# A change to a kernel

A Trainium2 kernel in raw Bass. Each change is traced through the code before it is run; then its result is given, and at the end why.

## The inputs

From the reference program:

~~~python
kernel_name = 'mk_hybrid_d1_jaxref_r4_d09ad8'
~~~

The reference program's inputs, by name, type and shape:

~~~text
L0_attn_a_x: float32 [8, 512, 1024]
L0_attn_a_attn_qkvw: float32 [1024, 3072]
L0_attn_a_attn_qkvb: float32 [3072]
L0_attn_a_attn_ow: float32 [1024, 1024]
L0_attn_a_attn_ob: float32 [1024]
L0_attn_b_bv_q: float32 [4, 256]
L0_attn_b_bv_k: float32 [4, 256]
L0_attn_b_bv_v: float32 [4, 256]
L0_ffn_weight: float32 [1024, 1024]
L0_ffn_bias: float32 [1024]
L0_ffn_centroids: float32 [64, 1024]
L0_ffn_assignments: int32 [1024]
~~~

## The kernel

This version passes the check below. Parts that the changes do not touch are left out, as marked.

~~~python
from contextlib import ExitStack
import concourse.bass as bass
from concourse import mybir
P = 128
ALU = mybir.AluOpType
ACT = mybir.ActivationFunctionType
AX = mybir.AxisListType
F32 = mybir.dt.float32
F16 = mybir.dt.float16
I32 = mybir.dt.int32
RMAX = bass.bass_isa.ReduceOp.max
HEADS_A = 32
# ... lines 13 to 19 left out
GH = 4
NC = 64
RING = 8
def wait(eng, sem, value):
    if not (isinstance(value, int) and value <= 0):
        eng.wait_ge(sem, value)
# ... lines 26 to 53 left out
    for half in range(2):
# ... lines 55 to 71 left out
def hybrid_layer(nc, x, qkvw, qkvb, ow, ob, bvq, bvk, bvv, fw, fb, cent, assign, out):
    B, S, H = x.shape
    C = H // P
    T = S // P
    HD = H // HEADS_A
    G = HEADS_A // GH
    assert HD * GH == P and S == 512 and H == 1024 and G == 8 and T == 4
    TOT = B * HEADS_A
    V1 = 2 * HD + 1
    wo_d = nc.dram_tensor("wo_scratch", (C, P, 2, H), F16).ap()
    hit_d = nc.dram_tensor("hit_scratch", (NC, H), F16).ap()
    ctx_d = nc.dram_tensor("ctx_scratch", (B * G, T, P, P), F32).ap()
# ... lines 84 to 89 left out
    x_t = x.rearrange("b (t p) h -> b t p h", p=P)
    out_t = out.rearrange("b (t p) h -> (b t) p h", p=P)
    ctx_t = ctx_d.rearrange("(b g) t p d -> b g t p d", g=G)
    with ExitStack() as top:
        phase_sems = []
        def sem(name):
            phase_sems.append(nc.alloc_semaphore(name=name))
            return phase_sems[-1]
# ... lines 98 to 101 left out
        def sb(stack, name, shape, dt=F32):
            return stack.enter_context(nc.sbuf_tensor(name, shape, dt))
        def ps(stack, name, shape):
            return stack.enter_context(nc.psum_tensor(name, shape, F32))
        ident = sb(top, "ident", [P, P])
        arena = sb(top, "arena", [P, 48 * H], F16)
        def part16(a, z):
            return arena[:, a * H:z * H]
# ... lines 110 to 118 stand in the diff
            BLOCKS = (("QK", 0), ("V", 0), ("QK", 1), ("V", 1), ("QK", 2), ("QK", 3))
            NB = len(BLOCKS)
            def half_of(j, i, a):
                return part16(8 * j + 4 * i + 2 * a, 8 * j + 4 * i + 2 * a + 2)
            def wqk(g, qk, a, c):
                return half_of(BLOCKS.index(("QK", g // 2)), qk, a)[:, 2 * P * c + P * (g % 2):2 * P * c + P * (g % 2) + P]
            def wv(half, a, c):
                return half_of(BLOCKS.index(("V", half)), c // 4, a)[:, S * (c % 4):S * (c % 4) + S]
# ... lines 127 to 130 left out
            with ExitStack() as p1:
# ... lines 132 to 138 left out
                xt = sb(p1, "xt", [P, 2, H])
                xnT = sb(p1, "xnT", [P, 2, 2, C, S], F16)
# ... lines 141 to 144 left out
                e32 = sb(p1, "e32", [P, 2, 2, S])
                ehi = sb(p1, "ehi", [P, 2, T, S], F16)
                elo = sb(p1, "elo", [P, 2, T, S], F16)
                stage = sb(p1, "stage", [P, 2, 512])
                nmax = sb(p1, "nmax", [P, 2, T])
                nrow = sb(p1, "nrow", [P, 2, 2, T], F16)
                zero4 = sb(p1, "zero4", [P, T])
                mxo = sb(p1, "mxo", [P, C])
                m1o, m2o, so = (sb(p1, n, [P, 1]) for n in ("m1o", "m2o", "so"))
# ... lines 154 to 162 stand in the diff
                st6 = sb(p1, "st6", [P, 2, 2, 6])
                mv = sb(p1, "mv", [P, 2, 2])
                rstd = sb(p1, "rstd", [P, 2])
# ... lines 166 to 172 stand in the diff
                ctx_v = ctx_ps[:, 0:T * V1].rearrange("p (t v) -> p t v", t=T)
                FIRST = T + 2
                x0_in = [sem(f"x0_in{t}") for t in range(FIRST)]
                stack_in = [sem(f"stack_in{i}") for i in range(2)]
                qk_out = [sem(f"qk_out{i}") for i in range(2)]
                row_in = [sem(f"row_in{i}") for i in range(2)]
                ctx_out = [sem(f"ctx_out{i}") for i in range(2)]
# ... lines 180 to 187 left out
                GROUPS = B * G
# ... lines 189 to 205 left out
                PRO = [("QK", m, qk) for m in range(2) for qk in range(2)] + [("V", 0, t, 0) for t in range(T)]
                order = list(PRO)
                fills, turns, leaves, splits = {}, {}, {}, {}
                def at(k):
                    return k // 4, k % 4
# ... lines 211 to 222 left out
                place = {u: i for i, u in enumerate(order)}
                ow_c = ow.rearrange("(c p) n -> c p n", p=P)
                fw_o = fw.rearrange("(o p) i -> o p i", p=P)
                raw = xt[:, 0]
                halves = xt[:, 1].bitcast(F16).rearrange("p (a n) -> p a n", a=2)
                bvx = xnT[:, 0, :, :, 0:P]
                OW_MAX = GH * (turn_group(B * T - 1) + 2)
                OW_SCALE = OW_MAX + C + 3
# ... lines 231 to 242 stand in the diff
                    load_at[first - 3] = n
# ... lines 244 to 269 left out
                with nc.Block() as block:
                    @block.sync
                    def _(sp):
# ... lines 273 to 304 left out
                        def out_weight(s):
# ... lines 306 to 314 left out
                            if not odd and 1 <= c <= C:
                                sp.wait_ge(wo_lo, c)
                                sp.dma_start(wo_d[c - 1], halves).then_inc(wo_out, 16)
                            if not odd and 0 <= c < C:
                                sp.wait_ge(omax_done, C)
                                wait(sp, wo_lo, c)
                                sp.dma_start(raw, ow_c[c]).then_inc(raw_in, 16)
                            c = s - WO_LOAD
                            if 0 <= c < C:
# ... lines 324 to 338 stand in the diff
                        for t in range(T):
                            sp.dma_start(x_first(t), x_t[t // T, t % T]).then_inc(x0_in[t], 16)
                        for n, (j, i) in enumerate(LOADS):
                            piece = raw_of(j, i).rearrange("p (c n) -> p c n", c=C if BLOCKS[j][0] == "QK" else C // 2)
# ... lines 343 to 366 left out
                                    context(m - 1)
# ... lines 368 to 374 stand in the diff
                            if not live(h):
                                return
                            if c == 0 and h % GH == 0:
                                pe.wait_ge(stack_in[h // GH % 2], 96 * (h // RING + 1))
                            wait(pe, ring_free, ring_max(h, c) - 1)
                            pe.matmul(ring_ps[:, ring_max(h, c) % 2, :], qs_v[0:3 * HD, h % RING, c, :],
                                      ks[0:3 * HD, h % RING, :], start=True, stop=True).then_inc(ring_full, 1)
                        def scores(h, c):
# ... lines 383 to 388 left out
                            mm = pe.matmul(st_ps[:, c // 2, c % 2, :], ks[0:3 * HD + 2, h % RING, P * c:P * c + P],
# ... lines 390 to 392 left out
                        def weighted(h, c):
# ... lines 394 to 403 left out
                            for t in range(T):
# ... lines 405 to 407 left out
                                mm = pe.matmul(ctx_v[:, t, 0:HD + 1], elo[:, h % 2, c, P * t:P * t + P],
# ... lines 409 to 412 left out
                        def unit(u, a, z):
                            if a == 0:
                                wait(pe, proj_free, place[u] - 1 if place[u] < len(PRO) else place[u])
                            if u[0] == "QK":
# ... lines 417 to 425 left out
                                for n in range(a, z):
                                    c, (wp, xp) = n // 3, ((0, 0), (0, 1), (1, 0))[n % 3]
                                    mm = pe.matmul(bank(u), wqk(g, qk, wp, c),
                                                   xnT[:, b % 2, xp, c, :], start=(n == 0), stop=(n == 23))
                            else:
# ... lines 431 to 435 left out
                                elif a == 0 and half == 0:
                                    pe.wait_ge(split_done, place["T", T * b + t, 1] + 1)
                                for n in range(a, z):
                                    c, (xp, wp) = n // 3, ((0, 0), (0, 1), (1, 0))[n % 3]
                                    mm = pe.matmul(bank(u), xnT[:, b % 2, xp, c, P * t:P * t + P],
                                                   wv(half, wp, c), start=(n == 0), stop=(n == 23))
                            if z == 24:
                                mm.then_inc(proj_full, 1)
# ... lines 444 to 461 stand in the diff
                                wait(pe, x0_lo, 2 * (t - 2) + half + 1)
                                for c in range(4):
                                    h0 = P * (4 * half + c)
                                    mm = pe.transpose(bank_first(t, half)[:, P * c:P * c + P], x_first(t)[:, h0:h0 + P], ident[:])
                                mm.then_inc(x0_turned, 1)
                        def turn(u):
# ... lines 468 to 471 left out
                            for c in range(4):
                                h0 = P * (4 * half + c)
                                mm = pe.transpose(proj_ps[:, P * c:P * c + P], xt[:, n % 2, h0:h0 + P], ident[:])
# ... lines 475 to 486 left out
                        for s in SLOTS:
                            for c in range(T):
# ... lines 489 to 493 left out
                                    weighted(s - 2, c)
# ... lines 495 to 504 stand in the diff
                            if not live(h):
# ... lines 506 to 525 left out
                        def hi_first(t):
                            for half in range(2):
                                act.wait_ge(x0_turned, 2 * t + half + 1)
                                nc.scalar.activation(xT_first(t, 0, half), bank_first(t, half).rearrange("p (c n) -> p c n", c=4),
                                                     ACT.Copy).then_inc(x0_hi, 1)
                        def normalise_x(n):
                            act.wait_ge(shift_done, n + 1)
                            nc.scalar.activation(xt[:, n % 2], xt[:, n % 2], ACT.Identity, scale=rstd[:, n % 2:n % 2 + 1],
                                                 bias=shift[:, n % 2:n % 2 + 1]).then_inc(xn_done, 1)
                        def out_weight_hi(c):
                            act.wait_ge(osc_done, 3)
# ... lines 537 to 542 stand in the diff
                                                 bias=shift[:, t % 2:t % 2 + 1]).then_inc(xn_done, 1)
                        def weight_hi(j):
                            v = BLOCKS[j][0] == "V"
                            act.wait_ge(p0_sc, 6 if v else 3)
                            for i in range(2):
                                wait(act, qkv_lo, 2 * (j - 1) + i + 1)
                                nc.scalar.activation(half_of(j, i, 0), raw_of(j, i), ACT.Copy, scale=sc[:, v:v + 1]).then_inc(qkv_hi, 1)
# ... lines 550 to 578 left out
                        for s in SLOTS:
                            for c in range(T):
# ... lines 581 to 592 left out
                                    out_weight_hi(j)
                                if c == 0 and s == WO_LOAD + 1:
# ... lines 595 to 600 stand in the diff
                            if not live(h):
                                return
                            dve.wait_ge(ring_full, ring_max(h, c) + 1)
                            dve.tensor_reduce(nmax[:, h % 2, c:c + 1], ring_ps[:, ring_max(h, c) % 2, :], AX.X, ALU.max,
                                              negate=True).then_inc(ring_free, 1)
# ... lines 606 to 656 left out
                        def out_weight_lo(c):
                            dve.wait_ge(wo_hi, c + 1)
                            dve.scalar_tensor_tensor(out=halves[:, 1], in0=raw, scalar=so[:, 0:1], in1=halves[:, 0],
                                                     op0=ALU.mult, op1=ALU.subtract).then_inc(wo_lo, 1)
                        def leave_bias(half):
                            cols = slice(S * half, S * half + S)
                            dve.wait_ge(ob_in, 16)
# ... lines 664 to 669 stand in the diff
                        def stats_first(t):
# ... lines 671 to 716 left out
                        for s in SLOTS:
                            for c in range(T):
# ... lines 719 to 735 left out
                                if c == 1 and s == WO_LOAD + 1:
# ... lines 737 to 744 stand in the diff
                            if not live(h):
                                return
                            pool.wait_ge(ehi_done, 2 * h + 2)
                            nc.gpsimd.tensor_tensor(elo[:, h % 2, 2:4, :], e32[:, 1], ehi[:, h % 2, 2:4, :],
                                                    ALU.subtract).then_inc(elo_pool, 1)
# ... lines 750 to 774 left out
                        def split(u):
                            i = place[u]
                            if u[0] == "QK":
                                m, qk = u[1], u[2]
                                src = stage[:, i % 2]
                                hi, lo = (qk_hl[:, qk, part, :] for part in range(2))
                                wait(pool, qk_out[qk], 16 * m)
                            elif u[0] == "T":
                                b, t, half = u[1] // T, u[1] % T, u[2]
                                src = stage[:, i % 2].rearrange("p (c n) -> p c n", c=4)
                                hi, lo = (xnT[:, b % 2, part, 4 * half:4 * half + 4, P * t:P * t + P] for part in range(2))
                            else:
                                b, t, half = u[1:]
                                heads = slice(16 * half, 16 * half + 16)
                                src = stage[:, i % 2].rearrange("p (h d) -> p h d", d=HD)
# ... lines 790 to 824 left out
                        for s in SLOTS:
                            for c in range(T):
# ... lines 827 to 834 left out
                                    shift_x(dev_at[s])
# ... lines 836 to 841 stand in the diff
            hit_rows = y32c[0:NC].bitcast(F16)
            centT = sb(p234, "centT", [P, 2, C, NC], F16)
            fbm = sb(p234, "fbm", [P, H])
            hits = sb(p234, "hits", [P, 2, NC])
            ones = sb(p234, "ones", [P, P])
            qsel = sb(p234, "qsel", [P, 2, B * T])
            e_w = sb(p234, "e_w", [P, 3])
            cent_scale = sb(p234, "cent_scale", [P, 1])
            mhalf = sb(p234, "mhalf2", [P, 1])
            D = H // HEADS_B
            wT = sb(p234, "wT", [P, 2, C, H], F16)
            hrow = sb(p234, "hrow", [P, H])
            vb = sb(p234, "vb", [P, H])
            cq = sb(p234, "cq", [P, C])
# ... lines 856 to 862 stand in the diff
                stgw = fw_raw
# ... lines 864 to 867 left out
                ct = sb(p2, "ct", [P, 3, H])
                cT = sb(p2, "cT", [P, 2, 2, C, P], F16)
                xb = sb(p2, "xb", [P, 4, H])
# ... lines 871 to 888 left out
                bind_in, bind, bind_sc, cq_in, first_in = (sem(n) for n in ("bind_in", "bind", "bind_sc", "cq_in", "first_in"))
                ct_in = [sem(f"ctx_in{i}") for i in range(3)]
                xb_in = [sem(f"xb_in{i}") for i in range(4)]
                x1_out = [sem(f"x1_out{i}") for i in range(4)]
                xT_out = [sem(f"xT1_out{i}") for i in range(2)]
                NT = B * T
                STEPS = range(NT + 4)
# ... lines 896 to 901 stand in the diff
                    @block.sync
                    def _(sp):
# ... lines 904 to 916 stand in the diff
                            sp.wait_ge(x1_done, 2 * n + 2)
                            sp.dma_start(x1_d[n], xb[:, n % 4]).then_inc(x1_out[n % 4], 16)
# ... lines 919 to 952 left out
                    def _(pe):
                        def turn_centroids():
                            for c in range(C):
                                mm = pe.transpose(c_ps[:, NC * c:NC * c + NC], cst[:, P * c:P * c + P], ident[0:NC, 0:NC])
                            mm.then_inc(c_turned, 1)
                        def turn_weights(k):
                            i = k - W_FIRST
# ... lines 960 to 989 stand in the diff
                            if not tile(n):
                                return
                            pe.wait_ge(xn_done, n + 1)
                            for half in range(2):
                                wait(pe, xT_lo, 2 * (n - 1) + half + 1)
                                for c in range(4):
                                    h0 = P * (4 * half + c)
                                    mm = pe.transpose(x_ps[:, half, P * c:P * c + P], xn[:, n % 2, h0:h0 + P], ident[:])
                                mm.then_inc(xT_full, 1)
                        def logits(n):
# ... lines 1000 to 1005 left out
                            for i in range(24):
                                c, (xp, wp) = i // 3, ((0, 0), (0, 1), (1, 0))[i % 3]
                                mm = pe.matmul(c_ps[:, 0:NC], xT[:, n % 2, xp, c, :], centT[:, wp, c, :], start=(i == 0), stop=(i == 23))
                            mm.then_inc(log_full, 1)
                        def ffn_early(half, a, z):
                            if a == 0:
                                pe.wait_ge(x1_done, 2 * (NT - 1) + half + 1)
                                pe.wait_ge(first_in, 32)
                                pe.wait_ge(w_lo, 2 * C)
                            for i in range(a, z):
# ... lines 1016 to 1022 stand in the diff
                            if k == NT + 1:
# ... lines 1024 to 1027 left out
                            turn_context(k + 1)
# ... lines 1029 to 1035 left out
                    def _(act):
                        def hi_centroids():
                            act.wait_ge(sc2, 3)
                            act.wait_ge(c_turned, 1)
                            nc.scalar.activation(centT[:, 0], c_ps[:, 0:C * NC].rearrange("p (c n) -> p c n", c=C), ACT.Copy,
                                                 scale=sc[:, 1:2]).then_inc(c_hi, 1)
                        def hi_weights(k):
                            i = k - 1 - W_FIRST
                            if not 0 <= i < 2 * C:
                                return
                            act.wait_ge(w_turned, i + 1)
# ... lines 1047 to 1057 stand in the diff
                            if not tile(n):
                                return
                            wait(act, log_full, n - 1)
                            wait(act, xT_out[n % 2], 16 * (n // 2))
                            for half in range(2):
                                act.wait_ge(xT_full, 2 * n + half + 1)
                                nc.scalar.activation(xT[:, n % 2, 0, 4 * half:4 * half + 4, :],
                                                     x_ps[:, half, :].rearrange("p (c n) -> p c n", c=4), ACT.Copy).then_inc(xT_hi, 1)
                        def exps(n):
                            if not tile(n):
                                return
                            i = n % 2
# ... lines 1070 to 1076 stand in the diff
                            exps(k - 3)
                            hi_context(k + 1)
# ... lines 1079 to 1081 left out
                    def _(dve):
# ... lines 1083 to 1117 left out
                        def lo_weights(k):
# ... lines 1119 to 1121 left out
                            cols = slice(512 * (i % 2), 512 * (i % 2) + 512)
                            dve.wait_ge(w_hi, i + 1)
                            dve.scalar_tensor_tensor(out=wT[:, 1, i // 2, cols], in0=t_ps[:, i % 2, :], scalar=sc[:, 2:3],
                                                     in1=wT[:, 0, i // 2, cols], op0=ALU.mult, op1=ALU.subtract).then_inc(w_lo, 1)
                        def residual(n, half):
# ... lines 1127 to 1136 stand in the diff
                            i = n % 2
                            wait(dve, xn_done, n - 1)
                            for half in range(2):
                                dve.wait_ge(x1_done, 2 * n + half + 1)
                                dve.bn_stats(st6[:, i, half, :], xb[:, n % 4, 512 * half:512 * half + 512]).then_inc(st_done, 1)
# ... lines 1142 to 1159 left out
                        def bind_step(j):
# ... lines 1161 to 1175 left out
                            else:
                                dve.tensor_scalar(hrow[:], hrow[:], s3[:, 0:1], None, ALU.mult).then_inc(bind, 1)
                        def norm(n):
# ... lines 1179 to 1181 left out
                            wait(dve, xT_full, 2 * (n - 2) + 2)
# ... lines 1183 to 1192 stand in the diff
                            if not tile(n):
                                return
                            for half in range(2):
                                dve.wait_ge(xT_hi, 2 * n + half + 1)
                                dve.tensor_tensor(xT[:, n % 2, 1, 4 * half:4 * half + 4, :], x_ps[:, half, :].rearrange("p (c n) -> p c n", c=4),
                                                  xT[:, n % 2, 0, 4 * half:4 * half + 4, :], ALU.subtract).then_inc(xT_lo, 1)
# ... lines 1199 to 1206 left out
                        def select(n):
# ... lines 1208 to 1211 left out
                            dve.tensor_scalar(thr[:, one], esum[:, one], HIT, None, ALU.mult).then_inc(thr_done, 1)
                            dve.wait_ge(thr_done, n + 1)
                            dve.tensor_scalar(hit[:, n % 2], ex[:, n % 2], thr[:, one], None, ALU.is_gt).then_inc(hit_done, 1)
                            dve.wait_ge(hit_done, n + 1)
# ... lines 1216 to 1222 stand in the diff
                            exponent(k - 3)
# ... lines 1224 to 1230 stand in the diff
                                centroid_max()
                            if k == 1:
                                centroid_scale()
# ... lines 1234 to 1247 stand in the diff
                                return
                            one = slice(n % 2, n % 2 + 1)
                            pool.wait_ge(mv_done, n + 1)
                            wait(pool, xn_done, n - 1)
# ... lines 1252 to 1258 stand in the diff
                            if k == 0:
# ... lines 1260 to 1265 left out
            with ExitStack() as p3:
# ... lines 1267 to 1332 left out
                with nc.Block() as block:
# ... lines 1334 to 1419 left out
                    def _(pe):
# ... lines 1421 to 1425 left out
                        def turn2(b, j):
# ... lines 1427 to 1437 left out
                            for c in range(4):
                                h0 = P * (4 * half + c)
                                mm = pe.transpose(s_ps[:, j % 2, P * c:P * c + P], xn2[:, t, h0:h0 + P], ident[:])
                            mm.then_inc(n_full, 1)
                        def ffn(b, u, a, z):
# ... lines 1443 to 1445 left out
                            cols = slice(512 * half, 512 * half + 512)
# ... lines 1447 to 1917 left out
def kernel(**inputs):
# ... lines 1919 to 1924 left out
    for name in _INS:
        a = _np.ascontiguousarray(inputs[name])
        arrays[f"in_{name}_dram"] = a
        args.append(nc.dram_tensor(f"in_{name}_dram", a.shape, _mybir.dt.from_np(a.dtype), kind="ExternalInput").ap())
    shape = inputs['L0_attn_a_x'].shape
    args.append(nc.dram_tensor("out_0_dram", shape, _mybir.dt.float32, kind="ExternalOutput").ap())
# ... lines 1931 to 1933 left out
~~~

## The check

Each version is built for the chip and then run in the instruction-level simulator with its race detector on. The run must end, and the outputs must be finite and agree with the reference within bounds. A version can fail by a data race, a semaphore race, a deadlock, NaN or inf, wrong values, a read of memory that it has not written, or a refusal by the build. The simulator fills memory that was never written with NaN and refuses most reads of bytes that still belong to an earlier tile.

## Change 1, to the kernel above

~~~diff
--- before.py
+++ after.py
@@ -110,9 +110,11 @@
         def part32(a, z):
             return arena[:, a * H:z * H].bitcast(F32)
         inv_o = sb(top, "inv_o", [P, 1])
+        ring_ps = ps(top, "ring_ps", [P, 2, 512])
         def wo_part(c):
             return part16(8 + 16 * (c // 4), 16 + 16 * (c // 4)).rearrange("p (a c n) -> p a c n", a=2, c=4)[:, :, c % 4]
-        kq, signs, obias, cst, asg, asgf, ct0 = (part32(a, a + 2) for a in (0, 2, 4, 6, 16, 18, 20))
+        kq, signs, obias, cst, asg, asgf, x0b = (part32(a, a + 2) for a in (0, 2, 4, 6, 16, 18, 20))
+        cT_second = part16(22, 24).rearrange("p (a c n) -> p a c n", a=2, c=C)
         cst, asg, asgf = cst[0:NC], asg[0:NC].bitcast(I32), asgf[0:NC]
         fw_raw = part32(32, 48).rearrange("p (c n) -> p c n", c=C)
         with ExitStack() as p01:
@@ -154,9 +156,10 @@
                 bvT, bvs = (sb(p1, n, [P, C]) for n in ("bvT", "bvs"))
                 ow_in = [sem(f"ow_in{i}") for i in range(2)]
                 (bvT_in, omax_done, oall_done, osc_done, wo_hi, wo_lo, bv_done, raw_in, wo_out, wo_in, ob_in, fw_in, small_in,
-                 bvx_hi, bvx_lo, bias_full, ob_done) = (sem(n) for n in (
+                 bvx_hi, bvx_lo, bias_full, ob_done, cx_in, x0b_in, cx_full, cx_hi, cx_lo, x0b_done, first_full) = (sem(n) for n in (
                     "bvT_in", "omax_done", "oall_done", "osc_done", "wo_hi", "wo_lo", "bv_done", "raw_in", "wo_out", "wo_in",
-                    "ob_in", "fw_in", "small_in", "bvx_hi", "bvx_lo", "bias_full", "ob_done"))
+                    "ob_in", "fw_in", "small_in", "bvx_hi", "bvx_lo", "bias_full", "ob_done", "cx_in", "x0b_in", "cx_full",
+                    "cx_hi", "cx_lo", "x0b_done", "first_full"))
                 sums = sb(p1, "sums", [P, 2, T, V1])
                 rsum = sb(p1, "rsum", [P, 2, T])
                 ctx = sb(p1, "ctx", [P, 2, T, P])
@@ -166,7 +169,6 @@
                 shift = sb(p1, "shift", [P, 2])
                 mhalf = sb(p1, "mhalf", [P, 1])
                 st_ps = ps(p1, "st_ps", [P, 2, 2, S])
-                ring_ps = ps(p1, "ring_ps", [P, 2, S])
                 ctx_ps = ps(p1, "ctx_ps", [P, 512])
                 proj_ps = ps(p1, "proj_ps", [P, 512])
                 qs_v = qs[:].rearrange("p r (q t) -> p r t q", t=T)
@@ -231,12 +233,17 @@
                 OW_SPLIT = OW_SCALE
                 WO_LOAD = OW_SPLIT + 2 * C + 2
                 REST = WO_LOAD + C
-                BIAS = REST + 2
-                assert WO_LOAD >= GH * (GROUPS - 4) and REST >= GH * (GROUPS - 2) and BIAS + 4 < TOT
+                CX_LOAD = WO_LOAD + 2
+                BIAS = WO_LOAD + 7
+                assert WO_LOAD >= GH * (GROUPS - 4) and REST >= GH * (GROUPS - 2) and BIAS + 6 < TOT
+                cx_turn_at = {(BIAS - 2, 2): (0, 0), (BIAS - 1, 1): (0, 1), (BIAS + 4, 3): (1, 0), (BIAS + 5, 1): (1, 1)}
+                bias_leave_at = {(BIAS + 2, 0): 0, (BIAS + 4, 1): 1}
+                cx_dst = (xnT[:, 0, :, :, P:2 * P], cT_second)
                 dead_row = max(place["QK", GROUPS - G - 1, 1], place["V", B - 2, T - 1, 1]) + 1
                 for half in range(2):
-                    for q in range(4):
-                        fills.setdefault((BIAS + 2 * half, q), []).append((("B", half), 6 * q, 6 * q + 6))
+                    for q in range(8):
+                        fills.setdefault(at(4 * BIAS + 9 * half + q), []).append((("B", half), 3 * q, 3 * q + 3))
+                        fills.setdefault(at(4 * (TOT - 2) + 8 * half + q), []).append((("O", half), 3 * q, 3 * q + 3))
                 load_at, stat_at, dev_at, xn_at = {}, {}, {}, {}
                 for n in range(FIRST, B * T):
                     first = GH * turn_group(n)
@@ -324,15 +331,22 @@
                                 sp.wait_ge(proj_full, place["V", B - 1, T - 1, 1] + 1)
                                 sp.wait_ge(wo_out, 16 * C)
                                 sp.dma_start(wo_part(c), wo_d[c]).then_inc(wo_in, 16)
+                            t = s - CX_LOAD
+                            if 0 <= t < 2:
+                                sp.wait_ge(wo_out, 16 * C)
+                                sp.wait_ge(ctx_out[0], 16 * GH)
+                                sp.wait_ge(ctx_out[1], 16 * GH)
+                                sp.dma_start(xt[:, t].rearrange("p (g d) -> p g d", d=P),
+                                             ctx_t[0, :, t].rearrange("g p d -> p g d")).then_inc(cx_in, 16)
+                            if t == 2:
+                                sp.wait_ge(proj_full, place["QK", GROUPS - 5, 1] + 1)
+                                sp.dma_start(x0b, x_t[0, 0]).then_inc(x0b_in, 16)
                             c = s - REST
                             if 0 <= c < C:
                                 sp.wait_ge(proj_full, place["QK", GROUPS - 1, 1] + 1)
                                 if c == 0:
                                     sp.dma_start(obias, ob.partition_broadcast(P)).then_inc(ob_in, 16)
                                 elif c == 1:
-                                    sp.dma_start(ct0.rearrange("p (g d) -> p g d", d=P),
-                                                 ctx_t[0, :, 0].rearrange("g p d -> p g d")).then_inc(small_in, 16)
-                                elif c == 2:
                                     sp.dma_start(cst, cent).then_inc(small_in, 16)
                                     sp.dma_start(asg, assign.partition_broadcast(NC)).then_inc(small_in, 16)
                                 sp.dma_start(fw_raw[:, c], fw_o[c]).then_inc(fw_in, 16)
@@ -368,7 +382,7 @@
                         for i in range(2):
                             sp.wait_ge(ctx_out[i], 16 * GROUPS // 2)
                         sp.wait_ge(fw_in, 16 * C)
-                        sp.wait_ge(small_in, 48)
+                        sp.wait_ge(small_in, 32)
                     @block.tensor
                     def _(pe):
                         def max_scores(h, c):
@@ -444,18 +458,42 @@
                         def bias_unit(u, a, z):
                             half = u[1]
                             if a == 0 and half == 0:
-                                pe.wait_ge(proj_free, len(order))
+                                pe.wait_ge(cx_lo, 2)
                                 pe.wait_ge(bvx_hi, 1)
                                 pe.wait_ge(bvx_lo, 1)
-                                pe.wait_ge(wo_in, 16 * C)
                             elif a == 0:
                                 pe.wait_ge(ob_done, 1)
+                            if half == 0:
+                                pe.wait_ge(wo_in, 16 * ((z + 2) // 3))
                             for n in range(a, z):
                                 c, (xp, wp) = n // 3, ((0, 0), (0, 1), (1, 0))[n % 3]
                                 mm = pe.matmul(proj_ps[:], bvx[:, xp, c, :], wo_part(c)[:, wp, S * half:S * half + S],
                                                start=(n == 0), stop=(n == 23))
                             if z == 24:
                                 mm.then_inc(bias_full, 1)
+                        def turn_context(t, half):
+                            if half == 0:
+                                pe.wait_ge(cx_in, 16 * t + 16)
+                            if t:
+                                pe.wait_ge(ob_done, 2)
+                            else:
+                                pe.wait_ge(proj_free, len(order))
+                            wait(pe, cx_lo, 2 * t + half)
+                            for c in range(4):
+                                h0 = P * (4 * half + c)
+                                mm = pe.transpose(proj_ps[:, P * c:P * c + P], xt[:, t, h0:h0 + P], ident[:])
+                            mm.then_inc(cx_full, 1)
+                        def project_first(u, a, z):
+                            half = u[1]
+                            if a == 0:
+                                pe.wait_ge(cx_lo, 2)
+                                pe.wait_ge(ring_free, T * TOT)
+                            for n in range(a, z):
+                                c, (xp, wp) = n // 3, ((0, 0), (0, 1), (1, 0))[n % 3]
+                                mm = pe.matmul(ring_ps[:, half, :], cx_dst[0][:, xp, c, :], wo_part(c)[:, wp, S * half:S * half + S],
+                                               start=(n == 0), stop=(n == 23))
+                            if z == 24:
+                                mm.then_inc(first_full, 1)
                         def turn_first(t):
                             pe.wait_ge(xn_done, t + 1)
                             for half in range(2):
@@ -495,10 +533,14 @@
                                 for f in fills.get((s, c), []):
                                     if f[0][0] == "B":
                                         bias_unit(*f)
+                                    elif f[0][0] == "O":
+                                        project_first(*f)
                                     else:
                                         unit(*f)
                                 if c == 0:
                                     weighted(s - 2, c)
+                                if (s, c) in cx_turn_at:
+                                    turn_context(*cx_turn_at[s, c])
                     @block.scalar
                     def _(act):
                         def exps(h, half):
@@ -537,6 +579,11 @@
                             act.wait_ge(raw_in, 16 * (c + 1))
                             wait(act, wo_out, 16 * c)
                             nc.scalar.activation(halves[:, 0], raw, ACT.Copy, scale=so[:, 0:1]).then_inc(wo_hi, 1)
+                        def hi_context(t, half):
+                            act.wait_ge(cx_full, 2 * t + half + 1)
+                            act.wait_ge(proj_full, place["QK", GROUPS - 1, 1] + 1)
+                            nc.scalar.activation(cx_dst[t][:, 0, 4 * half:4 * half + 4, :],
+                                                 proj_ps[:].rearrange("p (c n) -> p c n", c=4), ACT.Copy).then_inc(cx_hi, 1)
                         def normalise_first(t):
                             act.wait_ge(shift_done, t + 1)
                             nc.scalar.activation(x_first(t), x_first(t), ACT.Identity, scale=rstd[:, t % 2:t % 2 + 1],
@@ -595,6 +642,8 @@
                                     act.wait_ge(bv_done, 3)
                                     act.wait_ge(proj_full, dead_row)
                                     nc.scalar.activation(bvx[:, 0], bv_hl[:, 0].unsqueeze(2).to_broadcast([P, C, P]), ACT.Copy).then_inc(bvx_hi, 1)
+                                if (s, c) in cx_turn_at:
+                                    hi_context(*cx_turn_at[s, c])
                     @block.vector
                     def _(dve):
                         def max_of(h, c):
@@ -664,6 +713,10 @@
                             dve.wait_ge(bias_full, half + 1)
                             dve.scalar_tensor_tensor(out=obias[:, cols], in0=proj_ps[:], scalar=inv_o[:, 0:1], in1=obias[:, cols],
                                                      op0=ALU.mult, op1=ALU.add).then_inc(ob_done, 1)
+                        def lo_context(t, half):
+                            dve.wait_ge(cx_hi, 2 * t + half + 1)
+                            dve.tensor_tensor(cx_dst[t][:, 1, 4 * half:4 * half + 4, :], proj_ps[:].rearrange("p (c n) -> p c n", c=4),
+                                              cx_dst[t][:, 0, 4 * half:4 * half + 4, :], ALU.subtract).then_inc(cx_lo, 1)
                         dve.memset(mhalf[:], -0.5).then_inc(const_done, 1)
                         dve.memset(zero4[:], 0.0).then_inc(const_done, 1)
                         dve.memset(v_sb[:, :, :, HD:HD + 1], 1.0).then_inc(const_done, 1)
@@ -737,8 +790,10 @@
                                     dve.wait_ge(bv_done, 3)
                                     dve.wait_ge(proj_full, dead_row)
                                     dve.tensor_copy(bvx[:, 1], bv_hl[:, 1].unsqueeze(2).to_broadcast([P, C, P])).then_inc(bvx_lo, 1)
-                                if c == 2 and s in (BIAS + 1, BIAS + 3):
-                                    leave_bias((s - BIAS) // 2)
+                                if (s, c) in bias_leave_at:
+                                    leave_bias(bias_leave_at[s, c])
+                                if (s, c) in cx_turn_at:
+                                    lo_context(*cx_turn_at[s, c])
                     @block.gpsimd
                     def _(pool):
                         def lo_exps(h):
@@ -836,6 +891,10 @@
                                 if c == 1 and s == OW_SCALE - 1:
                                     pool.wait_ge(omax_done, C + 1)
                                     nc.gpsimd.partition_all_reduce(m2o[:], m1o[:], P, RMAX).then_inc(oall_done, 1)
+                                if c == 3 and s == BIAS + 5:
+                                    pool.wait_ge(x0b_in, 16)
+                                    pool.wait_ge(ob_done, 2)
+                                    nc.gpsimd.tensor_tensor(x0b, x0b, obias, ALU.add).then_inc(x0b_done, 1)
         end_phase()
         with ExitStack() as p234:
             y32c = sb(p234, "y32c", [P, 512])
@@ -856,7 +915,7 @@
             alpha = sb(p234, "alpha", [P, HEADS_B])
             m3, e3, s3 = (sb(p234, n, [P, 1]) for n in ("m3", "e3", "s3"))
             sig_scale = sb(p234, "sig_scale", [P, 1])
-            o_ps = ps(p234, "o_ps", [P, 2, 512])
+            o_ps = ring_ps
             fxT_first = part16(40, 44).rearrange("p (t a c n) -> p t a c n", t=2, a=2, c=C)
             EARLY = 2
             with ExitStack() as p2:
@@ -896,6 +955,8 @@
                 W_SCALE = C + 3
                 W_FIRST = W_SCALE + 1
                 BOUND = 25
+                TURNED = 2
+                PROJECTED = 1
                 def tile(n):
                     return 0 <= n < NT
                 with nc.Block() as block:
@@ -904,13 +965,14 @@
                         def load(n):
                             if not tile(n):
                                 return
-                            wait(sp, cT_full, 2 * (n - 3) + 2)
-                            if n:
+                            wait(sp, cT_full, 2 * (n - 3) + 2 - 2 * TURNED)
+                            if n >= TURNED:
                                 sp.dma_start(ct[:, n % 3].rearrange("p (g d) -> p g d", d=P),
                                              ctx_t[n // T, :, n % T].rearrange("g p d -> p g d")).then_inc(ct_in[n % 3], 16)
                             wait(sp, xn_done, n - 3)
                             wait(sp, x1_out[n % 4], 16 * (n // 4))
-                            sp.dma_start(xb[:, n % 4], x_t[n // T, n % T]).then_inc(xb_in[n % 4], 16)
+                            if n:
+                                sp.dma_start(xb[:, n % 4], x_t[n // T, n % T]).then_inc(xb_in[n % 4], 16)
                         def store_x1(n):
                             if not tile(n):
                                 return
@@ -960,30 +1022,31 @@
                             if not 0 <= i < 2 * C:
                                 return
                             c, half = i // 2, i % 2
-                            pe.wait_ge(cT_lo, 2 * (k + 1) + 1 + half)
+                            pe.wait_ge(cT_lo, 2 * (k + 1) + 1 + half - 2 * TURNED)
                             for o in range(4):
                                 mm = pe.transpose(t_ps[:, half, P * o:P * o + P], stgw[:, 4 * half + o, P * c:P * c + P], ident[:])
                             mm.then_inc(w_turned, 1)
                         def turn_context(n):
-                            if not tile(n):
-                                return
-                            wait(pe, ct_in[n % 3], 16 * (n // 3 + 1 if n % 3 else n // 3))
-                            src = ct[:, n % 3] if n else ct0
+                            if not tile(n) or n < TURNED:
+                                return
+                            pe.wait_ge(ct_in[n % 3], 16 * ((n + 1) // 3))
+                            src = ct[:, n % 3]
                             wait(pe, w_lo, min(n - 1 - W_FIRST, 2 * C))
                             for half in range(2):
-                                wait(pe, cT_lo, 2 * (n - 1) + half + 1)
+                                wait(pe, cT_lo, 2 * (n - 1) + half + 1 - 2 * TURNED)
                                 for c in range(4):
                                     h0 = P * (4 * half + c)
                                     mm = pe.transpose(t_ps[:, half, P * c:P * c + P], src[:, h0:h0 + P], ident[:])
                                 mm.then_inc(cT_full, 1)
                         def project(n, half):
-                            if not tile(n):
-                                return
-                            pe.wait_ge(cT_lo, 2 * n + 2)
+                            if not tile(n) or n < PROJECTED:
+                                return
+                            wait(pe, cT_lo, 2 * n + 2 - 2 * TURNED)
+                            src = cT[:, n % 2] if n >= TURNED else cT_second
                             wait(pe, x1_done, 2 * (n - 1) + half + 1)
                             for i in range(24):
                                 c, (xp, wp) = i // 3, ((0, 0), (0, 1), (1, 0))[i % 3]
-                                mm = pe.matmul(o_ps[:, half, :], cT[:, n % 2, xp, c, :], wo_part(c)[:, wp, 512 * half:512 * half + 512],
+                                mm = pe.matmul(o_ps[:, half, :], src[:, xp, c, :], wo_part(c)[:, wp, 512 * half:512 * half + 512],
                                                start=(i == 0), stop=(i == 23))
                             mm.then_inc(o_full, 1)
                         def turn_x(n):
@@ -1016,7 +1079,6 @@
                                 c, (xp, wp) = i // 3, ((0, 0), (0, 1), (1, 0))[i % 3]
                                 pe.matmul(o_ps[:, half, :], fxT_first[:, 0, xp, c, :], wT[:, wp, c, 512 * half:512 * half + 512],
                                           start=(i == 0), stop=(i == 23))
-                        turn_context(0)
                         for k in STEPS:
                             if k == NT:
                                 ffn_early(0, 0, 14)
@@ -1047,11 +1109,11 @@
                             nc.scalar.activation(wT[:, 0, i // 2, 512 * (i % 2):512 * (i % 2) + 512], t_ps[:, i % 2, :], ACT.Copy,
                                                  scale=sc[:, 2:3]).then_inc(w_hi, 1)
                         def hi_context(n):
-                            if not tile(n):
-                                return
-                            wait(act, o_full, 2 * (n - 2) + 2)
+                            if not tile(n) or n < TURNED:
+                                return
+                            wait(act, o_full, 2 * (n - 2) + 2 - 2 * PROJECTED)
                             for half in range(2):
-                                act.wait_ge(cT_full, 2 * n + half + 1)
+                                act.wait_ge(cT_full, 2 * n + half + 1 - 2 * TURNED)
                                 nc.scalar.activation(cT[:, n % 2, 0, 4 * half:4 * half + 4, :],
                                                      t_ps[:, half, :].rearrange("p (c n) -> p c n", c=4), ACT.Copy).then_inc(cT_hi, 1)
                         def hi_x(n):
@@ -1070,7 +1132,6 @@
                             act.wait_ge(ebias_done, n + 1)
                             nc.scalar.activation(ex[:, i], c_ps[:, 0:NC], ACT.Exp, bias=ebias[:, i:i + 1], scale=cent_scale[:, 0:1],
                                                  accum_out=esum[:, i:i + 1]).then_inc(ex_done, 1)
-                        hi_context(0)
                         for k in STEPS:
                             hi_weights(k)
                             hi_x(k - 2)
@@ -1127,10 +1188,11 @@
                             if not tile(n):
                                 return
                             cols = slice(512 * half, 512 * half + 512)
-                            dve.wait_ge(xb_done, n + 1)
-                            dve.wait_ge(o_full, 2 * n + half + 1)
+                            wait(dve, xb_done, n)
+                            wait(dve, o_full, 2 * (n - PROJECTED) + half + 1)
+                            src = xb[:, n % 4] if n else x0b
                             dve.scalar_tensor_tensor(out=xb[:, n % 4, cols], in0=o_ps[:, half, :], scalar=inv_o[:, 0:1],
-                                                     in1=xb[:, n % 4, cols], op0=ALU.mult, op1=ALU.add).then_inc(x1_done, 1)
+                                                     in1=src[:, cols], op0=ALU.mult, op1=ALU.add).then_inc(x1_done, 1)
                         def stats(n):
                             if not tile(n):
                                 return
@@ -1183,10 +1245,10 @@
                             dve.tensor_scalar(xn[:, n % 2], xb[:, n % 4], mv[:, n % 2, 0:1], rstd[:, n % 2:n % 2 + 1],
                                               ALU.subtract, ALU.mult).then_inc(xn_done, 1)
                         def lo_context(n):
-                            if not tile(n):
+                            if not tile(n) or n < TURNED:
                                 return
                             for half in range(2):
-                                dve.wait_ge(cT_hi, 2 * n + half + 1)
+                                dve.wait_ge(cT_hi, 2 * n + half + 1 - 2 * TURNED)
                                 dve.tensor_tensor(cT[:, n % 2, 1, 4 * half:4 * half + 4, :], t_ps[:, half, :].rearrange("p (c n) -> p c n", c=4),
                                                   cT[:, n % 2, 0, 4 * half:4 * half + 4, :], ALU.subtract).then_inc(cT_lo, 1)
                         def lo_x(n):
@@ -1216,7 +1278,8 @@
                             dve.tensor_reduce(qsel[:, 0, n:n + 1], hit[:, n % 2], AX.X, ALU.max)
                             dve.tensor_tensor(hits[:, 0], hits[:, 0], hit[:, n % 2], ALU.max).then_inc(acc_done, 1)
                             dve.wait_ge(acc_done, n + 1)
-                        lo_context(0)
+                        residual(0, 0)
+                        residual(0, 1)
                         for k in STEPS:
                             lo_weights(k)
                             stats(k - 1)
@@ -1224,7 +1287,8 @@
                             lo_x(k - 2)
                             norm(k - 1)
                             select(k - 3)
-                            residual(k, 0)
+                            if k:
+                                residual(k, 0)
                             bind_step(k - 2)
                             lo_context(k + 1)
                             if k == 0:
@@ -1234,14 +1298,15 @@
                                 lo_centroids()
                             weight_max(k)
                             weight_scale(k)
-                            residual(k, 1)
+                            if k:
+                                residual(k, 1)
                     @block.gpsimd
                     def _(pool):
                         nc.gpsimd.iota(cid[:], pattern=[[0, 1]], base=0, channel_multiplier=1).then_inc(cid_done, 1)
                         def biases(n):
                             if not tile(n):
                                 return
-                            pool.wait_ge(xb_in[n % 4], 16 * (n // 4 + 1))
+                            pool.wait_ge(xb_in[n % 4], 16 * ((n + 3) // 4))
                             nc.gpsimd.tensor_tensor(xb[:, n % 4], xb[:, n % 4], obias, ALU.add).then_inc(xb_done, 1)
                         def deviation(n):
                             if not tile(n):
@@ -1252,7 +1317,6 @@
                             nc.gpsimd.tensor_scalar(rstd[:, one], mv[:, n % 2, 1:2], LN_EPS, None, ALU.add).then_inc(var_done, 1)
                             pool.wait_ge(var_done, n + 1)
                             nc.gpsimd.tensor_tensor(rstd[:, one], rstd[:, one], mhalf[:], ALU.pow).then_inc(rstd_done, 1)
-                        biases(0)
                         for k in STEPS:
                             deviation(k - 1)
                             biases(k + 1)
~~~

### Trace

1. Hunks in order.
- `ring_ps` moves from p1 to `top` (2 banks). `ct0` becomes `x0b` (arena 20:22), and `cT_second` names arena 22:24.
- Seven semaphores are added: `cx_in`, `x0b_in`, `cx_full`, `cx_hi`, `cx_lo`, `x0b_done`, `first_full`.
- BIAS becomes `WO_LOAD + 7`. B fills become 8 pieces of 3 matmuls per half, and O fills, `cx_turn_at` and `bias_leave_at` are added.
- SP gains two context loads into `xt` and the `x0b` load. The `ct0` load goes, and `small_in` drops from 48 to 32.
- PE: `bias_unit` waits on partial `wo_in` counts, and `turn_context` and `project_first` are added.
- ACT, DVE and Pool gain `hi_context`, `lo_context` and the add `x0b + obias`.
- Phase 2: `o_ps = ring_ps`. Tiles 0 and 1 skip context turning, tile 0 skips projection, and the counts tied to these steps shift.

2. Slot numbers. `WO_LOAD` is `OW_MAX + 8 + 3 + 16 + 2`, with `OW_MAX` a multiple of 4, so it is 1 mod 4. The assert needs `WO_LOAD + 8 >= TOT - 8` and `WO_LOAD + 13 < TOT`. Hence `WO_LOAD = TOT-15`, `CX_LOAD = TOT-13`, `BIAS = TOT-8`, `REST = TOT-7`.

3. Does `proj_ps` stay exclusive? The order is turn (0,0) at (TOT-10,2), turn (0,1) at (TOT-9,1), B half 0 at (TOT-8,0)..(TOT-7,3), leave 0 at (TOT-6,0), B half 1 at (TOT-6,1)..(TOT-4,0), leave 1 at (TOT-4,1), then turns (1,0) and (1,1). `bias_unit` waits `cx_lo` 2, half 1 waits `ob_done` 1, turn (1,0) waits `ob_done` 2, and turn (1,1) waits `cx_lo` 3. Each change of writer has a wait on the last reader. ACT reads after `cx_full` and DVE reads after `cx_hi`, so those two engines do not meet in the bank.

4. Could turn (0,0) wait for a unit issued later? It needs `proj_free >= len(order)` by slot TOT-10. The fill schedule for the last QK units is left out, so this stays open.

5. `project_first` starts at (TOT-2,0) and waits `ring_free >= T*TOT`. That is met only if `max_scores` of head TOT-1 has already been issued, meaning a lead of at least two slots. The call in the slot loop is left out. Also open.

6. Arena lifetimes. `cT_second` and `x0b` lie in block 2, ("QK",1), whose last users are groups with g = 2, 3, the last being GROUPS-5. SP waits `place["QK", GROUPS-5, 1] + 1`, and `hi_context` waits for the last QK. Both are covered. `cT_second` holds 2*8*128 = 2048 fp16, exactly 2H. `cx_dst[0]` takes columns P:2P of `xnT[:, 0]`, beside `bvx` in 0:P, so they do not overlap.

7. `xt` reuse. The loads into `xt[:, 0]` and `xt[:, 1]` follow `wo_out >= 16*C`. The last store of `halves` is therefore complete, and it came after `wo_lo`, the last reader of `raw`. For DRAM, batch 0 has 8 groups, four on each `ctx_out`, so `16 * GH` = 64 is the right number. Closed.

8. Counting on `cx_in`. SP issues t=0 at slot TOT-13 and t=1 at TOT-12, both with `.then_inc(cx_in, 16)`. The second waits only for `wo_out` and the two `ctx_out`, all already met by t=0. No printed wait makes t=1 follow the completion of t=0. PE then runs `pe.wait_ge(cx_in, 16 * t + 16)`: for t=0 that is 16, out of a possible 32.

9. Which increments can meet 16? The Trainium skill's DMA page says completion is not FIFO per issuing engine. It also says that two DMAs in flight on one semaphore let the later one's engine completions fill the earlier count. Unless another wait orders them, eight increments from each DMA could make 16 while half of `xt[:, 0]` is stale. PE would transpose it. Being three slots later is not an order. By the printed lines this wait looks ambiguous.

10. The same question for `wo_in`. SP issues eight loads at slots WO_LOAD..WO_LOAD+7, each +16 on one semaphore, with waits only on `proj_full` and `wo_out` in the printed lines. The old wait was `16 * C`, the total, which is unambiguous. The new one is `16 * ((z + 2) // 3)`: z=3 gives 16, z=6 gives 32, z=12 gives 64, z=24 gives 128. Only the last is the total. At z=3 PE reads `wo_part(0)`, but the count alone does not rule out that the 16 include increments of `wo_part(1)` and later parts. The last load is issued in slot TOT-8, the slot where `bias_unit` begins. This looks like a second instance of the same fault. Separate semaphores such as `x0_in[t]`, `ct_in[n % 3]` and `xb_in[n % 4]` avoid it elsewhere.

11. Is there a hidden order? An SP wait on `cx_in` or `wo_in` itself, or on something derived from them, would give one. The counts `cx_full` and `bias_full`, derived from them, come after their loads. Lines left out could hold one, but the printed code shows none.

12. Phase 2 counts. `ct_in`: n=2,3,4 give 1, and n=5,6,7 give 2, matching the first and second use of each slot when n starts at 2. `xb_in`: `(n + 3) // 4` gives 1 for n=1..4 and 2 for n=5, right with n=0 absent. `xb_done` n is right because `biases` starts at 1. `load` frees `ct` by `2(n-3)+2-4`, the turn of tile n-3.

13. `hi_context(3)` waits `o_full` 2 (tile 1) and `hi_context(4)` waits 4 (tiles 1 and 2), so `cT[:, 0]` is free. `residual(0, half)` reads `o_ps`, written by `project_first`, and `x0b`, written by Pool after `ob_done` 2. Both were written in the previous phase, before `end_phase()`. It then writes `xb[:, 0]` with no earlier user. `project(1)` waits `x1_done` 1 and 2 before it overwrites each bank.

14. Space and operands. p1 keeps 2+4+1+1 = 8 PSUM banks. Any p0 PSUM is unseen. The Pool add uses SBUF only, and `project_first` writes one 512-column bank per half with `start` on its first matmul. Nothing illegal is visible.

15. Weighing. Deadlocks in steps 4 and 5 rest on unseen lines. The shared-semaphore waits in steps 8 to 10 follow from printed lines, and `cx_in` at 16 is met first. The forecast is a semaphore race at `turn_context(0, 0)`, or at the partial `wo_in` waits. What remains for a pass is a detector that takes same-queue DMAs as ordered.

Verdict before the run: it fails with a semaphore race (chance of passing: 29 in 100).

### Result

The version failed with a semaphore race.

~~~text
SemaphoreRace: PE (I-20480) waits for semaphore $133 wo_in >= 112, which can be met by SP (I-2149) (incremented it to 112) and also by SP (I-2167) (incremented it to 128): on hardware the wait may pass after either.
~~~

## Trying a fix

Step 10 found it: `wo_in` >= 112 is the z=21 wait of `bias_unit`, meant for seven loads, while SP's eighth, raising it to 128, can contribute early. Step 8's `cx_in` is counted in the same way. Each next load must follow the previous completion; an SP wait supplies that without more semaphores.

~~~diff
--- before.py
+++ after.py
@@ -331,4 +331,5 @@
                                 sp.wait_ge(proj_full, place["V", B - 1, T - 1, 1] + 1)
                                 sp.wait_ge(wo_out, 16 * C)
+                                wait(sp, wo_in, 16 * c)
                                 sp.dma_start(wo_part(c), wo_d[c]).then_inc(wo_in, 16)
                             t = s - CX_LOAD
@@ -337,4 +338,5 @@
                                 sp.wait_ge(ctx_out[0], 16 * GH)
                                 sp.wait_ge(ctx_out[1], 16 * GH)
+                                wait(sp, cx_in, 16 * t)
                                 sp.dma_start(xt[:, t].rearrange("p (g d) -> p g d", d=P),
                                              ctx_t[0, :, t].rearrange("g p d -> p g d")).then_inc(cx_in, 16)
~~~

Before load c, SP now sees all 16 * c increments, so every partial `wo_in` count names finished loads; `cx_in` gains the same order. The new waits depend only on DMAs already issued, so they add no cycle, semaphore or memory. What remains is a second fault behind the first, chiefly a deadlock from the left-out fills or `max_scores` calls of steps 4 and 5, or a race in the shifted counts. A pass is more likely. Chance of passing: 80 in 100.

The patched version passed the check.

The run confirms that ordering the loads clears the `wo_in` race and that no second fault lay behind it in the simulator; the version was not run on a chip. "Each next load must follow the previous completion" is too strong: separate semaphores, as in `x0_in[t]`, would also do, and so would issuing a later load only after PE's wait has passed. The patch gives up the overlap between successive loads, which separate semaphores would keep, and SP's later DMAs wait too. The `cx_in` line was not tested alone.

## Why change 1 failed

The deciding rule is on the Trainium skill's DMA page: two DMAs in flight on one semaphore let the later one's engine completions fill the earlier count. Before the change, `pe.wait_ge(wo_in, 16 * C)` asked for the full total, which no mixture of unfinished loads can reach. On a chip, `wo_part(6)` could reach PE partly stale and the error would enter `obias` (not run).

The trace in hindsight. Step 10 decided it. In step 15, PE does come to the `cx_in` wait first (slot TOT-10 against TOT-8), but the forecast of a race at `turn_context(0, 0)` did not come true: the check stopped at `wo_in`. The patched version orders the `cx_in` loads as well. Step 10 worked z=3, 6, 12 and 24 but not z=21, which the message names; why the lower counts were not named is not shown. Steps 4 and 5 rested on left-out lines; the patched version keeps those waits, so neither deadlocks in the simulator. The slot numbers of step 2 recount correctly.

To carry over. When a wait for the total of several DMAs on one semaphore is split into partial counts, check for each partial count whether a DMA it does not count can help to meet it; that is ruled out where every such DMA is issued after the counted DMAs have completed or after the wait itself, or where the DMAs use separate semaphores.
